# A change to a kernel

A Trainium2 kernel in raw Bass. Each change is traced through the code before it is run; then its result is given, and at the end why.

## The inputs

From the reference program:

~~~python
kernel_name = 'mk_gnn_preln_d1_gnn_r8_98e71b'
_drawn_inputs = setup_inputs
def setup_inputs(seed: int=0):
    np.random.seed(seed)
    _w = jnp.asarray
    def _rec_inputs():
        import jax
        import jax.numpy as jnp
        _gk = jax.random.key(seed)
        x = -0.0005121 + 1.001 * jax.random.normal(jax.random.fold_in(_gk, 1), (12500, 64), jnp.float32)
        _s = jax.random.randint(jax.random.fold_in(_gk, 2), (100000,), 0, 12500, jnp.int32)
        _d = jax.random.randint(jax.random.fold_in(_gk, 3), (100000,), 0, 12500, jnp.int32)
        _loop = jnp.arange(12500, dtype=jnp.int32)
        src = jnp.concatenate([_s, _d, _loop])
        dst = jnp.concatenate([_d, _s, _loop])
        _o = jnp.argsort(dst, stable=True)
        src = src[_o]
        dst = dst[_o]
        edge_weight1 = jax.random.uniform(jax.random.fold_in(_gk, 12), (212500, 1), jnp.float32, 0.0, 0.999999)
        return (x, src, dst, edge_weight1)
    x, src, dst, edge_weight1 = _rec_inputs()
    def _L0_gnn_setup():
        import jax, jax.numpy as jnp
        import numpy as np
        N_NODES = 6250
        N_EDGES = 100000
        NODE_NF = 64
        HIDDEN_NF = 128
        def _linear_params(key, fan_in, fan_out):
            kw, kb = jax.random.split(key)
            bound = 1.0 / np.sqrt(fan_in)
            W = jax.random.uniform(kw, (fan_in, fan_out), minval=-bound, maxval=bound, dtype=jnp.float32)
            b = jax.random.uniform(kb, (fan_out,), minval=-bound, maxval=bound, dtype=jnp.float32)
            return (W, b)
        key = jax.random.key(seed)
        ks = jax.random.split(key, 8)
        h = jax.random.normal(ks[0], (N_NODES, NODE_NF), dtype=jnp.float32)
        row = jax.random.randint(ks[1], (N_EDGES,), 0, N_NODES)
        col = jax.random.randint(ks[2], (N_EDGES,), 0, N_NODES)
        dist = jax.random.uniform(ks[3], (N_EDGES, 1), dtype=jnp.float32)
        eW1, eb1 = _linear_params(ks[4], 2 * NODE_NF + 1, HIDDEN_NF)
        eW2, eb2 = _linear_params(ks[5], HIDDEN_NF, HIDDEN_NF)
        nW1, nb1 = _linear_params(ks[6], HIDDEN_NF + NODE_NF, HIDDEN_NF)
        nW2, nb2 = _linear_params(ks[7], HIDDEN_NF, NODE_NF)
        return {'h': h, 'row': row, 'col': col, 'dist': dist, 'eW1': eW1, 'eb1': eb1, 'eW2': eW2, 'eb2': eb2, 'nW1': nW1, 'nb1': nb1, 'nW2': nW2, 'nb2': nb2}
    _L0_gnn_all = _L0_gnn_setup()
    _L0_gnn_in = {k: v for k, v in _L0_gnn_all.items() if k in ('eW1', 'eb1', 'eW2', 'eb2', 'nW1', 'nb1', 'nW2', 'nb2')}
    del _L0_gnn_all
    return {'x': x, 'src': src, 'dst': dst, 'edge_weight1': edge_weight1, 'L0_gnn_eW1': _L0_gnn_in['eW1'], 'L0_gnn_eb1': _L0_gnn_in['eb1'], 'L0_gnn_eW2': _L0_gnn_in['eW2'], 'L0_gnn_eb2': _L0_gnn_in['eb2'], 'L0_gnn_nW1': _L0_gnn_in['nW1'], 'L0_gnn_nb1': _L0_gnn_in['nb1'], 'L0_gnn_nW2': _L0_gnn_in['nW2'], 'L0_gnn_nb2': _L0_gnn_in['nb2']}
def setup_inputs(seed=0):
    import zlib
    import numpy as np
    out = dict(_drawn_inputs(seed))
    spreads = {}
    factors = {'edge_weight1': 43.543, 'L0_gnn_eb1': 2.706, 'L0_gnn_nb1': 4.602}
    for name, (base, spread) in spreads.items():
        noise = np.random.default_rng([zlib.crc32(name.encode()), seed]).standard_normal(out[name].shape)
        drawn = base * np.exp(spread * noise) if base else spread * noise
        out[name] = jnp.asarray(drawn.astype(out[name].dtype))
    for name, factor in factors.items():
        out[name] = (out[name] * factor).astype(out[name].dtype)
    return out
~~~

## The kernel

This version passes the check below. Parts that the changes do not touch are left out, as marked.

~~~python
import concourse.bass as bass
from concourse import mybir
from contextlib import ExitStack
N, NF, HF = 12500, 64, 128
E = 212500
P = 128
NB = (N + P - 1) // P
NPAD = NB * P
LAST = N - (NB - 1) * P
NBIN = NB + 1
C = 1664
LASTC = E - (P - 1) * C
GC = 4
SC = 32
NS = C // SC
LR = 2
R = 1 << LR
CHB = (SC * P + NBIN * (R - 1)) // (R * P) + 1
# ... lines 19 to 26 stand in the diff
BIGR = 8192
OFFC = BIGR >> (7 + LR) << LR
HC = SC // 2
def ge(eng, sem, val):
    if not isinstance(val, int) or val > 0:
        eng.wait_ge(sem, val)
def gnn(nc, x, src, dst, ew, eW1, eb1, eW2, eb2, nW1, nb1, nW2, nb2, out):
    fp32, bf16, i32 = mybir.dt.float32, mybir.dt.bfloat16, mybir.dt.int32
    ALU, ACT, AX = mybir.AluOpType, mybir.ActivationFunctionType, mybir.AxisListType
    ds = bass.ds
    rec_d = nc.dram_tensor("rec_d", (TRASH + NS * CH, R * 4), i32).ap()
    rows_d = rec_d[0:TRASH, :].rearrange("c (r w) -> (c r) w", w=4)
    q_d = nc.dram_tensor("q_d", (NPAD, HF), fp32).ap()
    hT_d = nc.dram_tensor("hT_d", (NF, NPAD), fp32).ap()
    with ExitStack() as ctx:
        def sb(name, shape, dt):
            return ctx.enter_context(nc.sbuf_tensor(name, shape, dt))
# ... lines 44 to 46 left out
        iob = sb("iob", [P, P], bf16)
        pidx = sb("pidx", [P, 1], fp32)
        identf = sb("identf", [P, P], fp32)
        identb = sb("identb", [P, P], bf16)
# ... lines 51 to 57 left out
        hpi = sb("hpi", [P, 2], i32)
        W1ab = sb("W1ab", [NF, 2, HF], fp32)
        c_bc = sb("c_bc", [P, HF], fp32)
        b2_bc = sb("b2_bc", [P, HF], fp32)
        b2s = sb("b2s", [P, 3, HF], bf16)
        b2r = sb("b2r", [P, HF], fp32)
        msk = sb("msk", [P, 3], fp32)
        B2 = sb("B2", [P, U, HF], bf16)
        W2 = sb("W2", [HF, HF], fp32)
        eb1c = sb("eb1c", [HF, 1], fp32)
        nb1c = sb("nb1c", [HF, 1], fp32)
        nW1a = sb("nW1a", [NF, HF], fp32)
        nW1b = sb("nW1b", [HF, HF], fp32)
        nW2s = sb("nW2s", [HF, NF], fp32)
        nb2_bc = sb("nb2_bc", [P, NF], fp32)
        P3all = sb("P3", [P, 3 * NPAD], bf16)
        P3 = [P3all[:, q * NPAD:(q + 1) * NPAD] for q in range(3)]
        XA = P3all[:, 0:2 * NB * NF].bitcast(fp32).rearrange("p (b f) -> p b f", f=NF)
        HA = P3all[0:NF, 2 * NB * NF:2 * NB * NF + 2 * NPAD].bitcast(fp32)
        BIG = sb("BIG", [P, NPAD], fp32)
        AGG = BIG
# ... lines 79 to 81 left out
        SRC = part(2 * C, C).bitcast(i32)
        DST = part(3 * C, C).bitcast(i32)
        AO = [part(2 * C + k * GC * P, GC * P).rearrange("p (c a) -> p c a", a=P) for k in range(4)]
# ... lines 85 to 90 left out
        T32 = part(o1, C).bitcast(i32)
        AB = [part(o1 + k * GC * P, GC * P).rearrange("p (c a) -> p c a", a=P) for k in range(2)]
        o1 += 2 * GC * P
        OREC = o1
        REC = [part(o1 + k * CW * 4, CW * 4).bitcast(i32) for k in range(4)]
        o1 += 16 * CW
        HOT = SC * NBIN
        OHA = part(NPAD - HOT, HOT).bitcast(bf16)
        assert max(o1, 4 * C + 16 * CW + C) <= NPAD - HOT
        OHS = sb("OHS", [P, 2 * HOT], bf16)
        OH = [t.rearrange("p (r u b) -> p r u b", r=4, b=NBIN) for t in (OHA, OHS[:, :])]
# ... lines 102 to 114 left out
        BT = sb("BT", [1, NT], i32)
        BK = sb("BK", [P, C], bf16)
        GA = sb("GA", [P, 4 * U * HF], fp32)
        used = [0]
        def ga(shape, dt):
            o, used[0] = used[0], used[0] + shape[1]
            assert used[0] <= 4 * U * HF
# ... lines 122 to 125 left out
        LB = [ga([P, P], fp32) for j in range(2)]
        nI = ga([P, NS], i32)
# ... lines 128 to 137 left out
        IDX = [ga([P, CHB], i32) for k in range(4)]
        cl = ga([P, 8], fp32)
        cli = ga([P, 1], i32)
# ... lines 141 to 144 left out
        PI = ga([P, 2 * SC], i32)
        i1 = ga([P, 2 * SC], i32)
        i2 = ga([P, 2 * SC], i32)
        i3 = ga([P, 2 * SC], i32)
        pki = ga([P, CW], i32)
        shi = ga([P, CW], i32)
        CB = 7
        NCH = NB // CB
        XC = [sb(f"XC{j}", [P, CB, NF], fp32) for j in range(2)]
        XM = sb("XM", [P, CB, NF], fp32)
        SQ = sb("SQ", [P, CB, NF], fp32)
        H = [sb(f"H{j}", [P, CB, NF], fp32) for j in range(2)]
        st = sb("st", [P, 4, CB], fp32)
# ... lines 158 to 171 stand in the diff
        INI = ED[:, 3072:3072 + IR * 4].bitcast(i32)
        DCI = ED[:, CH:CH + NS * CHB].rearrange("p (s m) -> p s m", m=CHB)
        IOT = ED[:, 3584:3584 + NG]
        o1 = CH + NS * CHB
        MM = ED[:, o1:o1 + CH // 2].bitcast(bf16)
# ... lines 177 to 183 stand in the diff
        s = {n: sem("s_" + n) for n in names}
        s_x = [sem(f"s_x{j}") for j in range(2)]
        s_hq = [sem(f"s_hq{j}") for j in range(2)]
        s_rec = [sem(f"s_rec{k}") for k in range(4)]
        s_g = [sem(f"s_g{k}") for k in range(4 * U)]
# ... lines 189 to 193 left out
        def blocks(g, engine):
            return nc.values_load_multi_w_load_instructions(
                BT[0:1, ds(g * U, U)], engines=[engine], min_val=0, max_val=(NB - 1) * P,
                skip_runtime_bounds_check_because="BT is clipped to them when it is made")[1]
        block = ctx.enter_context(nc.Block())
# ... lines 199 to 204 stand in the diff
        def node_steps(parts):
            at = {}
            for q in range(NCH):
                t0 = 14 + 28 * q
# ... lines 209 to 217 left out
        def stage_out(e, q):
# ... lines 219 to 221 left out
            e.dma_start(q_d[q * CB * P:(q + 1) * CB * P, :].rearrange("(b p) f -> p b f", p=P),
# ... lines 223 to 233 left out
        def _(e):
# ... lines 235 to 243 left out
            for t, a in ((W1ab[:, 0, :], eW1[0:NF, :]), (W1ab[:, 1, :], eW1[NF:2 * NF, :]),
                         (c_bc[:, :], eW1[2 * NF:2 * NF + 1, :].broadcast_to([P, HF])),
                         (b2_bc[:, :], eb2.rearrange("(a n) -> a n", a=1).broadcast_to([P, HF])),
                         (W2[:, :], eW2), (eb1c[:, :], eb1.rearrange("(n a) -> n a", a=1)),
                         (nb1c[:, :], nb1.rearrange("(n a) -> n a", a=1)),
                         (nW1a[:, :], nW1[0:NF, :]), (nW1b[:, :], nW1[NF:NF + HF, :]), (nW2s[:, :], nW2),
# ... lines 250 to 257 left out
            for q in range(NCH):
                ge(e, s["xm"], q - 1)
                if q == NCH - 1:
                    e.wait_ge(s["ms"], 4)
                load_x(XC[q % 2], q * CB, CB, s_x[q % 2])
                if q:
                    stage_out(e, q - 1)
# ... lines 265 to 285 stand in the diff
                a, b = q * QB, min(NB, (q + 1) * QB)
                e.dma_start(HA[:, a * P:b * P], hT_d[:, a * P:b * P]).then_inc(s_fx[q], 16)
                load_x(XA[:, a:b, :], a, b - a, s_fx[q])
            for q in range(NQ):
# ... lines 290 to 292 left out
        def _(e):
# ... lines 294 to 307 left out
            for t, pat, b0, cm in ((SI[:, :], [[CH, NS]], TRASH, 0), (DCI, [[CH // 2, NS], [P, CHB]], TRASH // 2, 1),
                                   (IOT, [[1, NG]], 0, 0), (IOJ, [[1, CH]], 0, 0)):
# ... lines 310 to 312 left out
            for q in range(NS):
                e.wait_ge(s["rec"], q + 1)
                for c in range(CHB):
                    e.indirect_dma_start(rec_d, bass.IndirectOffsetOnAxis(ap=IDX[q % 4][:, c:c + 1], axis=0),
                                         REC[q % 4][:, c * R * 4:(c + 1) * R * 4], None)\
                     .then_inc(s[f"scat{q % 4}"], 16)
# ... lines 319 to 340 stand in the diff
            def link(ins):
                own[0] += 1
                ins.then_inc(s_v, 1)
                e.wait_ge(s_v, own[0])
            def mark(ins):
                own[0] += 1
                ins.then_inc(s_v, 1)
                return own[0]
            e.wait_ge(s["io"], 5)
            link(e.tensor_copy(iob[:, :], iof[:, :]))
            e.tensor_scalar(identf[:, :], iof[:, :], pidx[:, :], None, ALU.is_equal)
            e.tensor_scalar(identb[:, :], iof[:, :], pidx[:, :], None, ALU.is_equal)
            e.tensor_scalar(LmM[:, :], iof[:, :], pidx[:, :], None, ALU.is_gt)
            e.tensor_scalar(Um[:, :], iof[:, :], pidx[:, :], None, ALU.is_le)
            link(e.tensor_scalar(NMI[:, :], iof[:, :], pidx[:, :], -float(BIGR), ALU.is_equal, ALU.mult))
            e.tensor_tensor(LmM[:, :], LmM[:, :], NMI[:, :], ALU.subtract).then_inc(s["cm"], 1)
            e.tensor_scalar(Lf[:, :], iof[:, :], pidx[:, :], None, ALU.is_gt)
            link(e.tensor_scalar(cl[:, 0:1], pidx[:, :], 1.0, None, ALU.add))
            e.tensor_scalar(cl[:, 1:2], pidx[:, :], float(NB), None, ALU.is_lt)
            e.tensor_scalar(cl[:, 2:3], pidx[:, :], float(NB), None, ALU.is_equal)
            link(e.tensor_scalar(DM[:, :], iof[:, :], cl[:, 0:1], None, ALU.is_equal))
            link(e.tensor_tensor(DM[:, :], identf[:, :], DM[:, :], ALU.subtract))
# ... lines 363 to 367 left out
            link(e.tensor_scalar(MK, iof4, hp[0:32, 0:1], None, ALU.is_equal))
            iof8 = iof[0:32, 0:8].rearrange("p (j l) -> p j l", l=1).broadcast_to([32, 8, 16])
            link(e.tensor_scalar(HMK, iof8, hp[0:32, 1:2], None, ALU.is_equal))
# ... lines 371 to 377 left out
            def counts(r):
                e.wait_ge(s["f1"], 2 * r + 2)
                link(e.tensor_tensor(M1, banks[r % 2][0:32, 0:256].rearrange("p (s j l) -> p s j l", j=4, l=16),
                                     MK.rearrange("p (s j) l -> p s j l", s=1).broadcast_to([32, 4, 4, 16]), ALU.mult))
                link(e.tensor_reduce(RR, M1.rearrange("p s j l -> p s l j"), axis=AX.X, op=ALU.add))
                ge(e, s["hc"], 4 * (r - 1))
                e.tensor_tensor(HM[r % 2].rearrange("p (s h l) -> p s h l", s=4, h=8),
                                HMK.rearrange("p (s h) l -> p s h l", s=1).broadcast_to([32, 4, 8, 16]),
                                RR.rearrange("p s (h l) -> p s h l", h=1).broadcast_to([32, 4, 8, 16]), ALU.mult)\
                 .then_inc(s["rr"], 1)
            for g in range(C // CG):
                j = g % 2
                ge(e, s["f1"], g - 1)
                for o, v, w in ((OA[j], HI, 8), (OB[j], LO, 16)):
                    ins = e.tensor_tensor(
                        o, iob[:, 0:w].rearrange("p (a w) -> p a w", a=1).broadcast_to([P, CG, w]),
                        v[:, g * CG:(g + 1) * CG].rearrange("p (c w) -> p c w", w=1).broadcast_to([P, CG, w]),
                        ALU.is_equal)
                ins.then_inc(s["o1"], 1)
# ... lines 397 to 402 left out
            link(e.tensor_scalar(nI[:, :], banks[2][:, 0:NS], float(R - 1), None, ALU.add))
# ... lines 404 to 441 left out
            def onehot(b):
# ... lines 443 to 445 left out
                e.tensor_tensor(OH[i % 2][:, r, u:u + 8, :], iota_b, bk, ALU.is_equal).then_inc(s["o2"], 1)
# ... lines 447 to 452 left out
            def places(i):
# ... lines 454 to 461 left out
                e.tensor_tensor(BF[k][:, :], i2[:, :], i3[:, :], ALU.add).then_inc(s["ps"], 1)
# ... lines 463 to 468 left out
            def colval(m):
# ... lines 470 to 473 left out
                e.tensor_tensor(BV[m % 2], OHB[m % 2].rearrange("p c (v b) -> p c v b", v=1).broadcast_to([P, 8, 2, CW]),
                                VAL[:, c:c + 8, :].rearrange("p c (v b) -> p c v b", b=1).broadcast_to([P, 8, 2, CW]),
                                ALU.mult).then_inc(s["bv"], 1)
# ... lines 477 to 482 left out
            def records(q):
# ... lines 484 to 500 left out
                e.scalar_tensor_tensor(out=IDX[k][:, :], in0=dsum[:, :], scalar=0.5, in1=DCI[:, q, :],
                                       op0=ALU.mult, op1=ALU.add).then_inc(s["dr"], 1)
                e.wait_ge(s_v, m2)
                e.tensor_scalar(rec[:, :, 0:1].bitcast(fp32), shi[:, :].rearrange("p (b w) -> p b w", w=1), -1.0,
                                None, ALU.add).then_inc(s["rec"], 1)
# ... lines 506 to 517 left out
            def norm1(q, _):
# ... lines 519 to 523 left out
                link(e.tensor_tensor(XM[:, :, :], X[:, :, :], bc(st[:, 1, :]), ALU.subtract))
# ... lines 525 to 527 left out
                link(e.tensor_tensor(SQ[:, :, :], XM[:, :, :], XM[:, :, :], ALU.mult))
                link(e.tensor_reduce(st[:, 2, :], SQ[:, :, :], axis=AX.X, op=ALU.add))
                e.tensor_scalar(st[:, 2, :], st[:, 2, :], 1.0 / NF, EPS, ALU.mult, ALU.add).then_inc(s["var"], 1)
            def norm2(q, _):
                e.wait_ge(s["rt"], q + 1)
                link(e.reciprocal(st[:, 3, :], st[:, 3, :]))
                link(e.tensor_tensor(XM[:, :, :], XM[:, :, :], bc(st[:, 3, :]), ALU.mult))
                ge(e, s["t1"], q - 1)
                e.tensor_scalar(H[q % 2][:, :, :], XM[:, :, :], 0.0, None, ALU.max).then_inc(s["h"], 1)
            def rest1(q, b):
                B = q * CB + b
                e.wait_ge(s["qc"], B + 1)
                o = HF * B
                e.tensor_tensor(RS[B % 2][:, :], banks[5][:, 0:HF], P3[0][:, o:o + HF],
                                ALU.subtract).then_inc(s["r1"], 1)
            def rest2(q, b):
                B = q * CB + b
                o = HF * B
                e.wait_ge(s["p2c"], B + 1)
                e.tensor_tensor(P3[2][:, o:o + HF], RS[B % 2][:, :],
                                P3[1][:, o:o + HF], ALU.subtract).then_inc(s["p3"], 1)
# ... lines 549 to 553 left out
            link(e.tensor_tensor(T32, T32, DST, ALU.add))
            link(e.tensor_scalar(VAL[:, :, 0:1], T32.rearrange("p (c w) -> p c w", w=1), 16384.0, None, ALU.add))
# ... lines 556 to 578 left out
            for q in range(3):
                e.tensor_scalar(msk[:, q:q + 1], pidx[:, :], float(q), None, ALU.is_equal)
# ... lines 581 to 584 left out
            for q in range(3):
                link(e.tensor_scalar(b2s[:, q, :], b2s[:, q, :], msk[:, q:q + 1], None, ALU.mult))
            link(e.tensor_tensor(b2s[:, 0, :], b2s[:, 0, :], b2s[:, 1, :], ALU.add))
            link(e.tensor_tensor(b2s[:, 0, :], b2s[:, 0, :], b2s[:, 2, :], ALU.add))
            link(e.tensor_copy(B2[:, :, :], b2s[:, 0:1, :].broadcast_to([P, U, HF])))
            link(e.memset(AGG[:, 0:OREC], 0.0))
# ... lines 591 to 636 stand in the diff
                for lo, hi, rows in ((a, min(b, NB - 1), P), (NB - 1, b, LAST)):
                    if lo < hi:
                        nbb = nb2_bc[0:rows, :].rearrange("p (a f) -> p a f", a=1).broadcast_to([rows, hi - lo, NF])
                        e.tensor_tensor(XA[0:rows, lo:hi, :], XA[0:rows, lo:hi, :], nbb, ALU.add).then_inc(s["fb"], 1)
            for q in range(NQ):
                bias(q)
            for q, nb in enumerate(nchunk):
# ... lines 644 to 646 left out
                z = banks[4 + q % 3][:, 0:nb * NF].rearrange("p (b f) -> p b f", f=NF)
                full_b = nb - (a + nb == NB)
                if full_b:
                    ins = e.tensor_tensor(XA[:, a:a + full_b, :], z[:, 0:full_b, :], XA[:, a:a + full_b, :], ALU.add)
                if full_b < nb:
                    ins = e.tensor_tensor(XA[0:LAST, NB - 1, :], z[0:LAST, full_b, :], XA[0:LAST, NB - 1, :], ALU.add)
                ins.then_inc(s["fo"], 1)
        @block.tensor
        def _(e):
            e.wait_ge(s["io"], 5)
            e.wait_ge(s["cm"], 1)
            def total(r):
                e.wait_ge(s["rr"], r + 1)
                for k in range(4):
                    e.matmul(banks[2][:, 4 * r + k:4 * r + k + 1], HM[r % 2][:, k * P:(k + 1) * P], onesf[0:32, 0:1],
                             start=True, stop=True).then_inc(s["hc"], 1)
            for q in range(NS):
                g, h = q // 2, q % 2
                e.wait_ge(s["o1"], g + 1)
                if q % 4 == 0:
                    ge(e, s["rr"], q // 4 - 1)
                for m in range(8):
                    c = SC * h + m * 4
                    last = e.matmul(banks[q // 4 % 2][0:32, q % 4 * 64:q % 4 * 64 + 64],
# ... lines 671 to 673 left out
                if h:
                    last.then_inc(s["f1"], 1)
# ... lines 676 to 679 left out
            e.matmul(banks[3][:, 0:NS], Lf[:, :], ccT[:, :], start=True, stop=True).then_inc(s["lb"], 1)
            e.wait_ge(s["tl"], 1)
            e.matmul(banks[4][:, 0:1], Lf[:, :], cl[:, 4:5], start=True, stop=True).then_inc(s["tb"], 1)
            e.wait_ge(s["df"], 1)
            e.matmul(banks[3][:, 0:NS], DM[:, :], dl[:, :], start=True, stop=True).then_inc(s["df"], 1)
            def ladder(t):
                i, u = t // NU, t % NU
                z = banks[i % 2][:, 0:4 * NBIN].rearrange("p (r b) -> p r b", b=NBIN)
                oh = OH[i % 2]
                e.wait_ge(s["o2"], 8 * i + (6 if u < 8 else 8))
                ge(e, s["tt"], t)
                if u == 0:
                    e.wait_ge(s["lbb"], 2 * i + 2)
                    for j in range(2):
                        last = e.matmul(z[:, 2 * j:2 * j + 2, :], LB[j][:, :],
                                        identf[:, 0:NBIN].rearrange("p (a b) -> p a b", a=1).broadcast_to([P, 2, NBIN]),
                                        start=(j == 0), stop=False, skip_group_check=True)
                    last.then_inc(s["bi"], 1)
                    for c in range(HC):
                        e.matmul(z.rearrange("p (s j) b -> p s j b", j=2)[:, :, 1, :], ones[:, :],
                                 oh.rearrange("p (s j) u b -> p s j u b", j=2)[:, :, 0, c, :],
                                 start=False, stop=False, skip_group_check=True)
                else:
                    e.matmul(z, NMI[:, :], oh[:, :, u - 1, :], start=False, stop=False, skip_group_check=True)
                    e.matmul(z, Um[:, :], oh[:, :, u - 1, :], start=False, stop=False, skip_group_check=True)
                e.matmul(z, LmM[:, :], oh[:, :, u, :], start=False, stop=(u == NU - 1), skip_group_check=True)\
                 .then_inc(s["p2"], 1)
            def place(v):
                q = v // 8
                if v % 8 == 0:
                    ge(e, s["up"], q - 1)
# ... lines 711 to 713 left out
                for k in range(GC):
                    last = e.matmul(banks[2 + q % 2][:, 0:2 * CW], AO[v % 4][:, k, :],
                                    BV[v // 2 % 2][:, v % 2 * GC + k, :, :].rearrange("p v b -> p (v b)"),
                                    start=(v % 8 == 0 and k == 0), stop=(v % 8 == 7 and k == GC - 1))
                last.then_inc(s["so"], 1)
            def chunks(q):
                e.wait_ge(s["mm"], 2 * q + 2)
                ge(e, s["dr"], q)
                for m in range(CHB):
                    last = e.matmul(banks[4][:, 3 * m:3 * m + 3], MM[0:NBIN, m * P:(m + 1) * P], dd3[0:NBIN, q, :],
                                    start=True, stop=True)
                last.then_inc(s["dd"], 1)
            def flip(q, hb):
                if hb == 0:
                    e.wait_ge(s["w"], 16 * 11)
                    e.wait_ge(s["h"], q + 1)
                    ge(e, s["r1"], CB * q)
                    ge(e, s["qc"], CB * q)
                else:
                    e.wait_ge(s["ht"], 2 * q + 1)
                for b in range(4 * hb, min(CB, 4 * hb + 4)):
                    last = e.matmul(banks[5][0:NF, (b - 4 * hb) * P:(b - 4 * hb + 1) * P],
                                    H[q % 2][:, b, :], identf[:, :], start=True, stop=True)
                last.then_inc(s["t1"] if hb else s["hd"], 1)
            def pq(q, b):
                B = q * CB + b
                e.wait_ge(s["ht"], 2 * (q + 1))
                ge(e, s["r1"], B)
                ge(e, s["qc"], B)
                e.matmul(banks[5][:, 0:2 * HF], HT[q % 2][:, b * P:(b + 1) * P],
                         W1ab[:, :, :].rearrange("p a b -> p (a b)"), start=True, stop=True).then_inc(s["pq"], 1)
            node = node_steps(((0, 6, lambda q, _: flip(q, 0)), (0, 8, lambda q, _: flip(q, 1)), (0, None, pq)))
            for t in range(NR + OFF + 3):
# ... lines 747 to 753 left out
                if 2 <= t < 14 and (t - 2) % 3 == 0:
                    k = (t - 2) // 3
                    e.wait_ge(s["m"], k + 1)
                    e.matmul(banks[4][0:1, 0:NG], ones[0:NB, 0:1],
                             MT[0:NB, 0:NG],
# ... lines 759 to 824 stand in the diff
            def inner(q):
                nb = nchunk[q]
                a = 4 * q
                for r0 in range(a // QB, (a + nb - 1) // QB + 1):
                    e.wait_ge(s_fx[r0], 32 + 16 * (r0 == NQ - 1))
                ge(e, s["fd"], q - 3)
                z = banks[q % 4][:, 0:nb * P]
                warm()
                e.matmul(z, nW1b[:, :], AGG[:, q * 512:q * 512 + nb * P], start=True, stop=False)
                warm()
                e.matmul(z, nW1a[:, :], HA[:, q * 512:q * 512 + nb * P], start=False, stop=True).then_inc(s["fz"], 1)
            def outer(r):
                e.wait_ge(s["fd"], r + 1)
                ge(e, s["fo"], r - 2)
                warm()
                warm()
                for b in range(nchunk[r]):
                    last = e.matmul(banks[4 + r % 3][:, b * NF:(b + 1) * NF], F1[r % 4][:, b * P:(b + 1) * P],
                                    nW2s[:, :], start=True, stop=True)
                last.then_inc(s["fu"], 1)
# ... lines 845 to 851 left out
        def _(e):
# ... lines 853 to 857 left out
            def base(i):
                e.wait_ge(s["dq"], 1)
                for j in range(2):
                    ge(e, s["bi"], i)
                    e.activation(LB[j][:, :], onesf[:, :], ACT.Copy, scale=lbR[:, 2 * i + j:2 * i + j + 1])\
                     .then_inc(s["lbb"], 1)
            def away(v):
                e.wait_ge(s["ps"], v // NU + 1)
                ge(e, s["a1"], v - 1)
                o = v % NU * GC
                for k in range(v % 2 == 0, GC):
                    ins = e.activation(AB[v % 2][:, k, :], iof[:, :], ACT.Abs,
                                       bias=AFn[v // NU % 2][:, o + k:o + k + 1])
                ins.then_inc(s["ab"], 1)
            def rowhot(v):
                e.wait_ge(s["ab"], v + 1)
                ge(e, s["so"], v - 3)
                k = int(v % 2 == 0)
                e.activation(AO[v % 4][:, k:GC, :], AB[v % 2][:, k:GC, :], ACT.Relu, scale=-1.0, bias=onesf[:, 0:1])\
                 .then_inc(s["a1"], 1)
            def chunksign(q, h):
                if h == 0:
                    ge(e, s["dd"], q)
                c = slice(h * (CHB // 2) * P, (CHB // 2) * P if h == 0 else CH)
                e.activation(MM[0:NBIN, c], IOJ[0:NBIN, c], ACT.Sign, bias=lbn[0:NBIN, q:q + 1]).then_inc(s["mm"], 1)
            def root(q, _):
                e.wait_ge(s["var"], q + 1)
                e.activation(st[:, 3, :], st[:, 2, :], ACT.Sqrt).then_inc(s["rt"], 1)
            def tohT(q, hb):
# ... lines 887 to 892 left out
                e.activation(HT[q % 2][:, hb * 512:hb * 512 + n], banks[5][0:NF, 0:n], ACT.Copy).then_inc(s["ht"], 1)
            def split1(q, b):
                B = q * CB + b
                o = HF * B
                e.wait_ge(s["pq"], B + 1)
                z = banks[5]
                e.activation(P3[0][:, o:o + HF], z[:, 0:HF], ACT.Copy)
                e.activation(QS[q % 2][:, b, :], z[:, HF:2 * HF], ACT.Copy).then_inc(s["qc"], 1)
            def split2(q, b):
                B = q * CB + b
                o = HF * B
                e.wait_ge(s["r1"], B + 1)
                e.activation(P3[1][:, o:o + HF], RS[B % 2][:, :], ACT.Copy).then_inc(s["p2c"], 1)
# ... lines 906 to 908 left out
            e.activation(VAL[:, :, 1:2], TWv.rearrange("p (c w) -> p c w", w=1), ACT.Copy).then_inc(s["vw"], 1)
            base(0)
            for t in range(NR + OFF + 3):
# ... lines 912 to 915 left out
                    away(v)
                if 0 <= v - 1 < NR:
                    rowhot(v - 1)
                if 0 <= v < NR and v % 8 in (1, 2):
# ... lines 920 to 956 stand in the diff
                e.activation(F1[q % 4][:, 0:nb * P], banks[q % 4][:, 0:nb * P], ACT.Silu, bias=nb1c[:, :])\
                 .then_inc(s["fd"], 1)
_INS = ["x", "src", "dst", "edge_weight1", "L0_gnn_eW1", "L0_gnn_eb1", "L0_gnn_eW2", "L0_gnn_eb2",
        "L0_gnn_nW1", "L0_gnn_nb1", "L0_gnn_nW2", "L0_gnn_nb2"]
# ... lines 961 to 974 left out
~~~

## The check

Each version is built for the chip and then run in the instruction-level simulator with its race detector on. The run must end, and the outputs must be finite and agree with the reference within bounds. A version can fail by a data race, a semaphore race, a deadlock, NaN or inf, wrong values, a read of memory that it has not written, or a refusal by the build. The simulator fills memory that was never written with NaN and refuses most reads of bytes that still belong to an earlier tile.

## Change 1, to the kernel above

~~~diff
--- before.py
+++ after.py
@@ -19,8 +19,11 @@
 CH = CHB * P
 CW = CHB * R
 U = 4
-NG = 469
-NT = NG * U
+S = 2 * U
+NSS = 235
+NT = NSS * S
+NG = NT // 4
+LOOP = (NSS - 2) // 4
 TRASH = NT * P // R
 CPT = P // R
 EPS = 1e-5
@@ -158,14 +161,14 @@
         HT = [sb(f"HT{j}", [NF, CB * P], fp32) for j in range(2)]
         QS = [sb(f"QS{j}", [P, CB, HF], fp32) for j in range(2)]
         RS = [sb(f"RS{j}", [P, HF], fp32) for j in range(2)]
-        RB = [sb(f"RB{k}", [P, U, 4], i32) for k in range(4)]
+        RB = [sb(f"RB{k}", [P, S, 4], i32) for k in range(4)]
         G = [GA[:, k * HF:(k + 1) * HF] for k in range(4 * U)]
-        OHb = [OHS[:, k * 512:(k + 1) * 512].rearrange("p (u a) -> p u a", a=P) for k in range(4)]
-        OHT = [OHS[:, 2048 + k * 512:2048 + (k + 1) * 512] for k in range(2)]
-        ED = sb("ED", [P, 8 * 512], fp32)
-        OHf = [ED[:, k * 512:(k + 1) * 512].rearrange("p (u a) -> p u a", a=P) for k in range(4)]
-        E1 = [ED[:, (4 + k) * 512:(5 + k) * 512] for k in range(2)]
-        E2 = [ED[:, (6 + k) * 512:(7 + k) * 512] for k in range(2)]
+        OHb = [OHS[:, k * S * P:(k + 1) * S * P].rearrange("p (u a) -> p u a", a=P) for k in range(4)]
+        OHT = [OHS[:, (4 + k) * S * P:(5 + k) * S * P] for k in range(2)]
+        ED = sb("ED", [P, 4 * S * P], fp32)
+        OHf = [ED[:, k * S * P:(k + 1) * S * P].rearrange("p (u a) -> p u a", a=P) for k in range(2)]
+        E1 = [ED[:, (4 + h) * 512:(5 + h) * 512] for h in range(2)]
+        E2 = [ED[:, (6 + h) * 512:(7 + h) * 512] for h in range(2)]
         F1 = E1 + E2
         IOJ = ED[:, 0:CH]
         IR = (NT + 15) // 16
@@ -177,7 +180,7 @@
         MT = ED[:, o1 + CH // 2:o1 + CH // 2 + 256].bitcast(bf16)
         assert o1 + CH // 2 + 256 <= 3072
         banks = [ctx.enter_context(nc.psum_tensor(f"bk{i}", [P, 512], fp32)) for i in range(8)]
-        TPb = [banks[k][:, :].bitcast(bf16)[:, 0:512] for k in range(2)]
+        TPb = [banks[k][:, :].bitcast(bf16) for k in range(2)]
         names = ("rr hc fb cst io w ms ed edc o1 f1 cc lb tl tb df dq m mb o2 p2 tt lbb bi cm vw ps bv a0 ab a1 so mm dd dr up rec "
                  "xm sq h t1 ht pq p1 r1 p2c p3 qc fin htd qd ini scat0 scat1 scat2 scat3 "
                  "gt oh st ad tp z1 z2 ap oT of e1 e2 zero var rt hd fz fu fo fd outs one").split()
@@ -199,6 +202,8 @@
         NU = 2 * SC // GC
         NR = NS // 2 * NU
         OFF = NU + 2
+        def there(i, k):
+            return not isinstance(i, int) or 0 <= 4 * i + k < NSS
         def batch(b):
             return b // 8, b % 2 * 2 + b % 8 // 4, b % 4 // 2 * 8
         LEAD = 14
@@ -265,21 +270,21 @@
             stage_out(e, NCH - 1)
             for k in range(4):
                 e.wait_ge(s[f"scat{k}"], 16 * CHB * (NS // 4))
-            rg = rows_d.rearrange("(g u p) w -> p g u w", p=P, u=U)
-            def load_rec(i, k):
-                g = i * 4 + k
-                ge(e, s["st"], g - 3)
-                ge(e, s["oh"], g - 3)
-                e.dma_start(RB[k][:, :, :], rg[:, ds(g, 1), :, :].rearrange("p a u w -> p (a u) w"))\
+            rg = rows_d.rearrange("(g u p) w -> p g u w", p=P, u=S)
+            def load_rec(b, k):
+                t = b + k
+                ge(e, s["st"], 2 * t - 6)
+                ge(e, s["oh"], 2 * t - 6)
+                e.dma_start(RB[k][:, :, :], rg[:, ds(t, 1), :, :].rearrange("p a u w -> p (a u) w"))\
                  .then_inc(s_rec[k], 16)
             for k in range(4):
                 load_rec(0, k)
-            with e.Fori(1, NG // 4) as i:
+            with e.Fori(1, NSS // 4) as i:
                 for k in range(4):
-                    load_rec(i, k)
-            for k in range(NG % 4):
-                load_rec(NG // 4, k)
-            e.wait_ge(s["z1"], NG)
+                    load_rec(i * 4, k)
+            for k in range(NSS % 4):
+                load_rec(NSS // 4 * 4, k)
+            e.wait_ge(s["z1"], 2 * NSS)
             for j in range(2):
                 e.wait_ge(s_hq[j], 32 * (NCH // 2))
             for q in range(NQ):
@@ -319,22 +324,22 @@
             e.wait_ge(s_hq[0], 32 * (NCH // 2))
             e.wait_ge(s_hq[1], 32 * (NCH // 2))
             def gather(i, k):
-                g = i * 4 + k
-                for u in range(U):
-                    if u == 0:
-                        ge(e, s["z1"], g - 3)
-                        e.wait_ge(s_rec[k], i * 16 + 16)
+                t = i * 4 + k
+                e.wait_ge(s_rec[k], i * 16 + 16)
+                for u in range(S):
+                    if u % U == 0:
+                        ge(e, s["z1"], 2 * t + (u // U - 3))
                         e.sem_inc(s["gt"], 1)
-                    e.indirect_dma_start(G[k * U + u], None, q_d,
+                    e.indirect_dma_start(G[k % 2 * S + u], None, q_d,
                                          bass.IndirectOffsetOnAxis(ap=RB[k][:, u, 1:2], axis=0))\
-                     .then_inc(s_g[k * U + u], 16)
+                     .then_inc(s_g[k % 2 * S + u], 16)
             for k in range(4):
                 gather(0, k)
-            with e.Fori(1, NG // 4) as i:
+            with e.Fori(1, NSS // 4) as i:
                 for k in range(4):
                     gather(i, k)
-            for k in range(NG % 4):
-                gather(NG // 4, k)
+            for k in range(NSS % 4):
+                gather(NSS // 4, k)
         @block.vector
         def _(e):
             own = [0]
@@ -591,46 +596,53 @@
             for k in range(4):
                 e.wait_ge(s[f"scat{k}"], 16 * CHB * (NS // 4))
             e.memset(AGG[:, OREC:NPAD], 0.0).then_inc(s["ad"], 1)
-            def build(g, k, n):
-                e.wait_ge(s_rec[k], n * 16 + 16)
-                ge(e, s["tp"], g - 3)
-                ge(e, s["of"], g - 3)
-                for u in range(U):
-                    ins = e.tensor_scalar(OHb[k][:, u, :], iob[:, :], RB[k][:, u, 0:1].bitcast(fp32),
-                                          None, ALU.is_equal)
-                ins.then_inc(s["oh"], 1)
-            def weigh(i, k):
-                for u in range(U):
-                    e.wait_ge(s_g[k * U + u], i * 16 + 16)
-                    ins = e.scalar_tensor_tensor(out=G[k * U + u], in0=c_bc[:, :],
-                                                 scalar=RB[k][:, u, 2:3].bitcast(fp32),
-                                                 in1=G[k * U + u], op0=ALU.mult, op1=ALU.add)
-                ins.then_inc(s["st"], 1)
-            def add(g, k):
-                e.wait_ge(s["ap"], g + 1)
-                vs = blocks(g, mybir.EngineType.DVE)
-                for u, v in enumerate(vs):
-                    e.wait_ge(s["ad"], g * U + (u + 1))
-                    e.tensor_tensor(AGG[:, ds(v, P)], banks[6 + k % 2][:, u * P:(u + 1) * P],
-                                    AGG[:, ds(v, P)], ALU.add).then_inc(s["ad"], 1)
-            build(0, 0, 0)
-            for k in range(4):
-                build(k + 1, (k + 1) % 4, (k + 1) // 4)
-                weigh(0, k)
-                if k >= 2:
-                    add(k - 2, k - 2)
-            with e.Fori(1, NG // 4 - 1) as i:
+            def build(i, k, u):
+                t = i * 4 + k
+                if u == 0:
+                    e.wait_ge(s_rec[k % 4], (i + k // 4) * 16 + 16)
+                if u % U == 0:
+                    ge(e, s["tp"], 2 * t + (u // U - 7))
+                    ge(e, s["of"], 2 * t + (u // U - 7))
+                ins = e.tensor_scalar(OHb[k % 4][:, u, :], iob[:, :], RB[k % 4][:, u, 0:1].bitcast(fp32),
+                                      None, ALU.is_equal)
+                if u % U == U - 1:
+                    ins.then_inc(s["oh"], 1)
+            def weigh(i, k, us):
+                for u in us:
+                    j = k % 2 * S + u
+                    e.wait_ge(s_g[j], (i * 2 + k // 2) * 16 + 16)
+                    ins = e.scalar_tensor_tensor(out=G[j], in0=c_bc[:, :],
+                                                 scalar=RB[k % 4][:, u, 2:3].bitcast(fp32),
+                                                 in1=G[j], op0=ALU.mult, op1=ALU.add)
+                    if u % U == U - 1:
+                        ins.then_inc(s["st"], 1)
+            def add(i, k, u, vs):
+                t = i * 4 + k
+                if u % U == 0:
+                    e.wait_ge(s["ap"], 2 * t + (u // U + 1))
+                    vs[:] = blocks(t * 2 + u // U, mybir.EngineType.DVE)
+                v = vs[u % U]
+                e.wait_ge(s["ad"], t * S + (u + 1))
+                e.tensor_tensor(AGG[:, ds(v, P)], banks[6 + u // U][:, u % U * P:(u % U + 1) * P],
+                                AGG[:, ds(v, P)], ALU.add).then_inc(s["ad"], 1)
+            def step(i, k):
+                vs = []
+                for u in range(S):
+                    if there(i, k - 3):
+                        add(i, k - 3, u, vs)
+                    if there(i, k + 2):
+                        build(i, k + 2, u)
+                if there(i, k):
+                    weigh(i, k, (6, 7))
+                if there(i, k + 1):
+                    weigh(i, k + 1, range(6))
+            for k in (-2, -1, 0, 1, 2, 3):
+                step(0, k)
+            with e.Fori(1, LOOP) as i:
                 for k in range(4):
-                    build(i * 4 + (k + 1), (k + 1) % 4, i + (k + 1) // 4)
-                    weigh(i, k)
-                    add(i * 4 + (k - 2), k % 4)
-            for g in range(4 * (NG // 4 - 1), NG):
-                if g + 1 < NG:
-                    build(g + 1, (g + 1) % 4, (g + 1) // 4)
-                weigh(g // 4, g % 4)
-                add(g - 2, (g - 2) % 4)
-            for g in (NG - 2, NG - 1):
-                add(g, g % 4)
+                    step(i, k)
+            for k in range(NSS + 3 - 4 * LOOP):
+                step(LOOP, k)
             def bias(q):
                 a, b = q * QB, min(NB, (q + 1) * QB)
                 e.wait_ge(s_fx[q], 32 + 16 * (b == NB))
@@ -759,66 +771,67 @@
                              start=True, stop=True).then_inc(s["mb"], 1)
                 for f, q, b in node.get(t, ()):
                     f(q, b)
-            def mA(g, k):
-                e.wait_ge(s["oh"], g + 1)
-                ge(e, s["oT"], g - 1)
-                tp = TPb[k % 2]
-                for u in range(U):
-                    last = e.transpose(tp[:, u * P:(u + 1) * P], OHb[k][:, u, :], identb[:, :])
-                last.then_inc(s["tp"], 1)
-            def mB(g, k):
-                vs = blocks(g, mybir.EngineType.PE)
-                e.wait_ge(s["oT"], g + 1)
-                e.wait_ge(s["st"], g + 1)
-                ge(e, s["e1"], g - 1)
+            def mA(i, k):
+                t = i * 4 + k
+                for h in range(2):
+                    e.wait_ge(s["oh"], 2 * t + (h + 1))
+                    ge(e, s["oT"], 2 * t + (h - 3))
+                    for u in range(h * U, h * U + U):
+                        last = e.transpose(TPb[k % 2][:, u * P:(u + 1) * P], OHb[k % 4][:, u, :], identb[:, :])
+                    last.then_inc(s["tp"], 1)
+            def mB(i, k, h):
+                t = i * 4 + k
+                vs = blocks(t * 2 + h, mybir.EngineType.PE)
+                e.wait_ge(s["oT"], 2 * t + (h + 1))
+                e.wait_ge(s["st"], 2 * t + (h + 1))
+                ge(e, s["e1"], 2 * t + (h - 1))
                 for u, v in enumerate(vs):
-                    z = banks[2 + k % 2][:, u * P:(u + 1) * P]
-                    e.matmul(z, G[k * U + u], identf[:, :], start=True, stop=False)
+                    z = banks[2 + h][:, u * P:(u + 1) * P]
+                    w = h * U + u
+                    e.matmul(z, G[k % 2 * S + w], identf[:, :], start=True, stop=False)
                     for q in range(3):
-                        last = e.matmul(z, P3[q][:, ds(v, HF)], OHT[k % 2][:, u * P:(u + 1) * P],
+                        last = e.matmul(z, P3[q][:, ds(v, HF)], OHT[k % 2][:, w * P:(w + 1) * P],
                                         start=False, stop=(q == 2))
                 last.then_inc(s["z1"], 1)
-            def mC(g, k):
-                e.wait_ge(s["e1"], g + 1)
-                ge(e, s["e2"], g - 1)
-                z = banks[4 + k % 2]
+            def mC(i, k, h):
+                t = i * 4 + k
+                e.wait_ge(s["e1"], 2 * t + (h + 1))
+                ge(e, s["e2"], 2 * t + (h - 1))
+                z = banks[4 + h]
                 e.matmul(z[:, :], ones[:, :], B2[:, :, :].rearrange("p a b -> p (a b)"), start=True, stop=False)
                 for u in range(U):
-                    last = e.matmul(z[:, u * HF:(u + 1) * HF], E1[k % 2][:, u * P:(u + 1) * P], W2[:, :],
+                    last = e.matmul(z[:, u * HF:(u + 1) * HF], E1[h][:, u * P:(u + 1) * P], W2[:, :],
                                     start=False, stop=(u == U - 1))
                 last.then_inc(s["z2"], 1)
-            def mD(g, k):
-                e.wait_ge(s["e2"], g + 1)
-                e.wait_ge(s["of"], g + 1)
-                ge(e, s["ad"], (g - 1) * U + 1)
+            def mD(i, k, h):
+                t = i * 4 + k
+                e.wait_ge(s["e2"], 2 * t + (h + 1))
+                e.wait_ge(s["of"], 2 * t + (h + 1))
+                ge(e, s["ad"], t * S + (h * U + U + 1 - S))
                 for u in range(U):
-                    last = e.matmul(banks[6 + k % 2][:, u * P:(u + 1) * P], E2[k % 2][:, u * HF:(u + 1) * HF],
-                                    OHf[k][:, u, :], start=True, stop=True)
+                    last = e.matmul(banks[6 + h][:, u * P:(u + 1) * P], E2[h][:, u * HF:(u + 1) * HF],
+                                    OHf[k % 2][:, h * U + u, :], start=True, stop=True)
                 last.then_inc(s["ap"], 1)
+            def step(i, k):
+                if there(i, k + 1):
+                    mA(i, k + 1)
+                for h in range(2):
+                    if there(i, k - 1):
+                        mC(i, k - 1, h)
+                    if there(i, k - 2):
+                        mD(i, k - 2, h)
+                if there(i, k):
+                    for h in range(2):
+                        mB(i, k, h)
             e.wait_ge(s["p3"], NB)
             e.wait_ge(s["qc"], NB)
-            for k in range(4):
-                mA(k, k)
-                if k >= 2:
-                    mD(k - 2, k - 2)
-                if k >= 1:
-                    mC(k - 1, k - 1)
-                mB(k, k)
-            with e.Fori(1, NG // 4) as i:
+            for k in (-1, 0, 1, 2, 3):
+                step(0, k)
+            with e.Fori(1, LOOP) as i:
                 for k in range(4):
-                    g = i * 4 + k
-                    mA(g, k)
-                    mD(i * 4 + (k - 2), (k - 2) % 4)
-                    mC(i * 4 + (k - 1), (k - 1) % 4)
-                    mB(g, k)
-            for g in range(4 * (NG // 4), NG):
-                mA(g, g % 4)
-                mD(g - 2, (g - 2) % 4)
-                mC(g - 1, (g - 1) % 4)
-                mB(g, g % 4)
-            mD(NG - 2, (NG - 2) % 4)
-            mC(NG - 1, (NG - 1) % 4)
-            mD(NG - 1, (NG - 1) % 4)
+                    step(i, k)
+            for k in range(NSS + 2 - 4 * LOOP):
+                step(LOOP, k)
             e.wait_ge(s["ad"], NT + 1)
             def warm():
                 e.matmul(banks[7][:, :], ones[:, :], B2[:, :, :].rearrange("p a b -> p (a b)"), start=True, stop=True)
@@ -920,37 +933,46 @@
                     chunksign(v // 8, v % 8 - 1)
                 for f, q, b in node.get(t, ()):
                     f(q, b)
-            def tcopy(g, k):
-                e.wait_ge(s["tp"], g + 1)
-                ge(e, s["z1"], g - 1)
-                e.activation(OHT[k % 2], TPb[k % 2], ACT.Copy).then_inc(s["oT"], 1)
-                ge(e, s["ap"], g - 3)
-                e.activation(OHf[k], OHb[k], ACT.Copy).then_inc(s["of"], 1)
-            def silu1(g, k):
-                e.wait_ge(s["z1"], g + 1)
-                ge(e, s["z2"], g - 1)
-                e.activation(E1[k % 2], banks[2 + k % 2][:, :], ACT.Silu, bias=eb1c[:, :]).then_inc(s["e1"], 1)
-            def silu2(g, k):
-                e.wait_ge(s["z2"], g + 1)
-                ge(e, s["ap"], g - 1)
-                e.activation(E2[k % 2], banks[4 + k % 2][:, :], ACT.Silu).then_inc(s["e2"], 1)
+            def tcopy(i, k, h):
+                t = i * 4 + k
+                c = slice(h * 512, h * 512 + 512)
+                e.wait_ge(s["tp"], 2 * t + (h + 1))
+                ge(e, s["z1"], 2 * t + (h - 3))
+                e.activation(OHT[k % 2][:, c], TPb[k % 2][:, c], ACT.Copy).then_inc(s["oT"], 1)
+            def fcopy(i, k, h):
+                t = i * 4 + k
+                c = slice(h * U, h * U + U)
+                e.wait_ge(s["oh"], 2 * t + (h + 1))
+                ge(e, s["ap"], 2 * t + (h - 3))
+                e.activation(OHf[k % 2][:, c, :], OHb[k % 4][:, c, :], ACT.Copy).then_inc(s["of"], 1)
+            def silu1(i, k, h):
+                t = i * 4 + k
+                e.wait_ge(s["z1"], 2 * t + (h + 1))
+                ge(e, s["z2"], 2 * t + (h - 1))
+                e.activation(E1[h], banks[2 + h][:, :], ACT.Silu, bias=eb1c[:, :]).then_inc(s["e1"], 1)
+            def silu2(i, k, h):
+                t = i * 4 + k
+                e.wait_ge(s["z2"], 2 * t + (h + 1))
+                ge(e, s["ap"], 2 * t + (h - 1))
+                e.activation(E2[h], banks[4 + h][:, :], ACT.Silu).then_inc(s["e2"], 1)
+            def step(i, k):
+                for h in range(2):
+                    if there(i, k - 2):
+                        silu2(i, k - 2, h)
+                    if there(i, k - 1):
+                        silu1(i, k - 1, h)
+                for f, o in ((tcopy, 0), (fcopy, -1)):
+                    if there(i, k + o):
+                        for h in range(2):
+                            f(i, k + o, h)
             e.wait_ge(s["w"], 16 * 11)
             for k in range(4):
-                tcopy(k, k)
-                if k:
-                    silu2(k - 1, k - 1)
-                silu1(k, k)
-            with e.Fori(1, NG // 4) as i:
+                step(0, k)
+            with e.Fori(1, LOOP) as i:
                 for k in range(4):
-                    g = i * 4 + k
-                    tcopy(g, k)
-                    silu2(i * 4 + (k - 1), (k - 1) % 4)
-                    silu1(g, k)
-            for g in range(4 * (NG // 4), NG):
-                tcopy(g, g % 4)
-                silu2(g - 1, (g - 1) % 4)
-                silu1(g, g % 4)
-            silu2(NG - 1, (NG - 1) % 4)
+                    step(i, k)
+            for k in range(NSS + 2 - 4 * LOOP):
+                step(LOOP, k)
             for q, nb in enumerate(nchunk):
                 e.wait_ge(s["fz"], q + 1)
                 ge(e, s["fu"], q - 3)
~~~

### Trace

1. The diff, in order.
 - Constants: `S=8`, `NSS=235`, `NT=1880` (was 1876), `NG=470`, `LOOP=58`. TRASH follows.
 - Buffers: `RB` doubles, `OHb` is 4×1024 bf16 columns of OHS, `OHT` 2×1024, `OHf` two buffers of 1024 in ED. `TPb` now covers all 1024 bf16 of banks 0 and 1.
 - Sync: `load_rec` moves supertiles of 8.
 - Pool: gather uses `G[k % 2 * S + u]` and `s_g`.
 - Vector: build, weigh and add run in a skewed `step`.
 - Tensor: mA..mD work in halves h, banks 0/1, 2+h, 4+h, 6+h.
 - Scalar: tcopy, fcopy, silu1 and silu2 work in halves.

2. Do the sizes fit? HOT = 32·99 = 3168, so OHS has 6336 columns and OHT ends at 6144. ED stays 4096 wide: OHf 0..2047, E1 2048..3071, E2 to 4095. IOT ends at 3584+470 = 4054. MT has 512 bf16 columns for 470, and `banks[4][0:1, 0:NG]` fits 512 fp32. RB grows by 4·64 = 256 bytes. Rows: 60160·4 = 240640 = 235·8·128, so `rg` divides exactly. G uses 16 slots of 16.

3. Trip counts. `Fori(1, 58)` covers i = 1..57. Vector's last loop step is t = 231, building 233; its tail k = 0..5 reaches t = 237, whose add would be 234, the last tile. Tensor's tail k = 0..4 reaches 236, giving mD(234). Scalar's tail does silu2(234) at 236 and fcopy(234) at 235. Loads and gathers run i = 58 with k = 0..2. All 235 supertiles are covered once.

4. Can RB be overwritten early? `ge(e, s["st"], 2 * t - 6)`: for t = 4 the value is 2, meaning both halves of weigh(0), hence gather 0 landed, and `oh` 2 means build(0) is done. That closes it. s_rec waits use `(i + k // 4) * 16 + 16`; for build(57,5) that is round 58, slot 1, tile 233. Correct.

5. G reuse: gather(t), half h, waits `z1` ≥ 2t+h-3, which is mB(t-2,h) complete. For t = 2, h = 0 the value is 1. `s_g[j]` counts every second tile: `(i * 2 + k // 2) * 16 + 16`, for t = 6 (i=1,k=2) 64, the fourth use of that slot. Correct, and the next increment cannot start before z1, which follows the wait.

6. Other buffers, with n = 2t+h. OHb: `tp` and `of` ≥ n-7 clear tile t-4. OHT: `z1` ≥ n-3 clears t-2. OHf: `ap` ≥ n-3 clears t-2. E1: `z2` ≥ n-1; E2: `ap` ≥ n-1. Banks 2+h: `e1` ≥ n-1. Banks 4+h: `e2` ≥ n-1. Banks 6+h: `ad` ≥ 8t+4h-3 = 4(n-1)+1, all adds of n-2 given the initial 1 from memset. Each new writer has its reader behind a wait.

7. Does st count in order? weigh(k+1, range(6)) posts the first half at u=3; the next step's (6,7) posts the second. The sequence stays monotonic. AGG adds remain chained by `ad` ≥ 8t+u+1.

8. Is there a cycle? Tensor step k needs build(k+1) from Vector step k-1, silu1(k-1) and silu2(k-2) from Scalar step k, add(k-3) from Vector step k, tcopy(k) from Scalar step k. Scalar step k needs mC(k-2), mB(k-1), mA(k), all in Tensor step k-1. Vector step k needs mD(k-3), Tensor step k-1. Weigh(k+1) at Vector step k needs gather(k+1), which needs mB(k-1), Tensor step k-1. Each dependency points backward or to an already reachable step, so no cycle is found. Registers per `blocks` call are handled by an unseen allocator and are not judged.

9. Banks 0 and 1 now hold two halves that have separate increments. mA writes half 0, increments `tp` to 2t+1, then writes half 1 in the same bank after only `oh` ≥ 2t+2 and `oT` ≥ 2t-2. tcopy(t,0) waits `tp` ≥ 2t+1 and reads `TPb[k % 2][:, 0:512]`. The PSUM page of the Trainium skill says that a TensorE write and a ScalarE read in one bank and quadrant collide even on disjoint columns. Does something keep half 1's transposes off tcopy(t,0)?

10. Steady trip, t = 5. In Scalar's step tcopy(5,0) follows silu1(4,1), which waits `z1` ≥ 10, that is mB(4,1). In Tensor's order mA(5) comes in step 4 before mB(4), and the skill's TensorE page says matmuls complete in program order. Both halves of mA(5) are thus finished before tcopy(5,0). Reverse direction: mA(t,0) reuses the bank of t-2 while tcopy(t-2,1) could read; mB(t-2,1) earlier on the queue waited `oT` ≥ 2(t-2)+2. The steady state is ordered by the skew.

11. First trip, t = 0. Scalar's `step(0, 0)` has there(0,-2) and there(0,-1) false, so no silu precedes. tcopy(0,0,0) has only `e.wait_ge(s["tp"], 1)`; the z1 wait is on -3 and is skipped. Tensor's `step(0, -1)` issues mA(0,0): four transposes, tp = 1, then `oh` ≥ 2, with the oT wait on -2 skipped, and four more transposes to columns 512..1023 of bank 0. Vector's `oh` says nothing of Scalar. Hence transposes u = 4..7 write bank 0 on all partitions while Scalar reads bank 0, with no edge either way.

12. Do they overlap in time? If `oh` is already 2 when Tensor arrives, half 1 follows half 0 immediately as Scalar starts. If not, Vector needs four short compares, while Scalar's 512-column copy takes several hundred ns. Both cases plausibly overlap. The other visible uses of shared banks, such as flip's `ht` wait before its second half, keep engines apart by bank; the new start-up pair does not.

13. Weighing: addresses, counts, reuse waits and liveness all close. The one open place is bank 0 at supertile 0, where the ordering that the skew gives later is missing. The byte ranges are disjoint, so a detector that looked only at bytes would let it through, and values would be correct. Since a PSUM bank conflict counts as a race here, the forecast is a race at the first tcopy, with moderate confidence.

Verdict before the run: it fails with a data race (chance of passing: 45 in 100).

### Result

The version failed with a data race.

~~~text
PsumBankConflict: PSUM bank conflict (core 0): PE WRITE(bk0) and the earlier Activation READ(bk0) both use PSUM bank 0, partitions 0-31, and nothing orders them: the earlier instruction is Activation instruction #2369 and engine PE is only synchronized with Activation instructions through #2368.
Prior Instruction I-22895 : ACT Activation wait:S[s_tp]>=1 out=[dt.bfloat16@OHS_set+4096:[[6336, 128], [1, 512]]] in=[dt.bfloat16@bk0_set:[[1024, 128], [1, 512]], 0, 1, 0] func=ActivationFunctionType.Copy  update:S[s_oT]++1
Current Instruction I-15534 :  PE Matmult wait:S[s_oh]>=2 out=[dt.bfloat16@bk0_set+512:[[1024, 128], [1, 128]]] in=[dt.bfloat16@identb_set:[[128, 128], [1, 128]], dt.bfloat16@OHS_set+512:[[6336, 128], [1, 128]]] start_tensor_calc=True stop_tensor_calc=True is_transpose=True tile_size=(128, 128) tile_position=(0, 0) 
~~~

## Trying a fix

Steps 9 and 11 found it: the Activation `tcopy` READ of bk0, released by `s_tp` ≥ 1, and the PE transpose at bk0+512, released by `s_oh` ≥ 2, are unordered halves of supertile 0. The copy has to wait for both halves, 2t+2.

~~~diff
--- before.py
+++ after.py
@@ -937,5 +937,5 @@
                 t = i * 4 + k
                 c = slice(h * 512, h * 512 + 512)
-                e.wait_ge(s["tp"], 2 * t + (h + 1))
+                e.wait_ge(s["tp"], 2 * t + 2)
                 ge(e, s["z1"], 2 * t + (h - 3))
                 e.activation(OHT[k % 2][:, c], TPb[k % 2][:, c], ACT.Copy).then_inc(s["oT"], 1)
~~~

The new count orders every transpose of a supertile before either copy. The reverse edge holds already: `mB(t-2, 1)` waits for both copies before `mA(t, 0)` enters the queue. No cycle arises, since `mA(t, 1)` needs only its own build and copies of t-2. Banks 2 to 7 are split by half with matching counts. A second fault that the first stopped short remains the main risk, chiefly in left-out lines or late in the run. Chance of passing: 85 in 100.

The patched version passed the check.

The pass confirms that the single line `e.wait_ge(s["tp"], 2 * t + 2)` is enough for the check, and that the check finds no second fault behind it; the patched version was not run on a chip. It cures the fault. At supertile 0 it gives up the overlap of the first half's copy with the second half's transposes; from supertile 1 on the skew already keeps the two apart. Posting `tp` once per supertile, with both waits rescaled, would be another place to mend.

## Why change 1 failed

The deciding rule is in the PSUM page of the Trainium skill, and the detector applies it too: conflicts go by bank and partitions, so disjoint columns do not help. In the old kernel a bank held four transposes with one `tp` increment after all of them, and `tcopy` waited for it.

A chip would be harmed if the accesses overlap: the page reports `PSUM_COLLISION` and mostly wrong data for the reader. How often they overlap is not run.

The trace in hindsight. The forecast was right, for the right cause. Step 9 found the early increment and step 11 decided the case. The skipped `oT` wait, whose value is -2, is why the second half's transposes carry no wait on Activation.

Step 10 holds: `silu1(4, 1)` waits for `z1` ≥ 10, behind mA(5) in PE order. At supertile 1 `silu1(0, 1)` likewise waits for `z1` ≥ 2, behind mA(1), so only supertile 0 was open.

Step 12 guessed at timing; the message needs only the missing order. Step 13's doubt whether the detector works by bank is settled: it does. Its "values would be correct" is not run, and the PSUM page predicts mostly wrong reads on a chip if they overlap. Step 8 left register allocation unjudged.

To carry over. When a PSUM bank's fill is split into halves with a semaphore increment each, check whether the reader of the first half can run while TensorE writes the second. Check the start-up trips apart, where a skewed pipeline's other waits are absent or have values of zero or less.
